# A change to a kernel

A Trainium2 kernel in raw Bass. Each change is traced through the code before it is run; then its result is given, and at the end why.

## The inputs

From the reference program:

~~~python
kernel_name = 'mk_perceiver_d1_seqx_r8_8704a6'
~~~

The reference program's inputs, by name, type and shape:

~~~text
x: float32 [1, 64, 256]
ctx_2048: float32 [1, 6272, 256]
L0_xattn_Wq: float32 [256, 256]
L0_xattn_Wk: float32 [256, 256]
L0_xattn_Wv: float32 [256, 256]
L0_attn_wq_codes: float32 [256, 2048]
L0_attn_wq_scales: float32 [8, 2048]
L0_attn_bq: float32 [2048]
L0_attn_wk_codes: float32 [256, 2048]
L0_attn_wk_scales: float32 [8, 2048]
L0_attn_bk: float32 [2048]
L0_attn_wv_codes: float32 [256, 2048]
L0_attn_wv_scales: float32 [8, 2048]
L0_attn_bv: float32 [2048]
L0_attn_wo_codes: float32 [2048, 256]
L0_attn_wo_scales: float32 [64, 256]
L0_attn_bo: float32 [256]
L0_ffn_gate_w: float32 [8, 256]
L0_ffn_gate_bias: float32 [8]
L0_ffn_shared_gw: float32 [704, 256]
L0_ffn_shared_dw: float32 [256, 352]
L0_ffn_up_w: float32 [8, 352, 256]
L0_ffn_down_w: float32 [8, 256, 176]
~~~

## The kernel

This version passes the check below. Parts that the changes do not touch are left out, as marked.

~~~python
from contextlib import ExitStack
import concourse.bass as bass
from concourse import mybir
F32 = mybir.dt.float32
F32R = mybir.dt.float32r
F16 = mybir.dt.float16
U32 = mybir.dt.uint32
ACT = mybir.ActivationFunctionType
ALU = mybir.AluOpType
AX_X = mybir.AxisListType.X
P = 128
N = 64
D = 256
DC = D // P
M = 6272
T = M // P
XH, XD = 32, 8
PAIRS = XH // 2
TERMS = 3
ROWS = TERMS * XD
RT = P // 2
PR = 2 * ROWS
KC = PAIRS * RT // P
VW = 2 * XD + 1
CT = 32
CG = P // CT
HALF = N * XH // 2
SH, SD = 16, 128
HJ = SH // 2
HB = HJ // 2
FEAT = SH * SD
QB = 32
WS = 1024
RING = 2
NSL = DC * FEAT // WS
NB = D // QB
NQKV = 3 * NSL
UNITS = 4 * NSL
E, TOPK, H, HS = 8, 2, 176, 352
HC = H // 2
NR = E // 2 + 1
U = 8
PROJ, KV, TR, PV = 5, 4, 3, -1
FIRST, LAST = -(PROJ + 1), T - PV
HEAD = KV
LOOP0 = 1 - PV
ITERS = (T - PROJ - 1 - LOOP0) // U
LOOP1 = LOOP0 + ITERS * U
LAG = 7
DEQ0, DEQ = 3, 3
LN_EPS, RMS_EPS = 1e-5, 1e-6
class Tile:
    def __init__(self, i, c):
        self.i, self.c = i, c
    def ahead(self, k):
        return Tile(self.i, self.c + k)
    def exists(self):
        return self.i is not None or 0 <= self.c < T
    def slot(self, n):
        return self.c % n
    def count(self, per=1, plus=0):
        at = per * self.c + plus
        if self.i is None:
            return at if at > 0 else None
        return self.i * (U * per) + at
    def landed(self):
        n = (self.c // 4 + 1) * 16
        return n if self.i is None else self.i * (16 * U // 4) + n
def steps(engine, body, after):
    for c in range(FIRST, LOOP0):
        body(Tile(None, c))
        if c in after:
            after[c]()
    with engine.Fori(0, ITERS) as i:
        for j in range(U):
            body(Tile(i, LOOP0 + j))
    for c in range(LOOP1, LAST + 1):
        body(Tile(None, c))
def wait(engine, semaphore, count):
    if count is not None:
        engine.wait_ge(semaphore, count)
def perceiver(nc, x, ctx_t, xwq, xwkv, codes, scales, wo_scales, qkv_bias, bo, gate_w, gate_bias,
              up_w, down_w, eye, expert_ids, pair_heads, out):
    with ExitStack() as stack:
        def sb(name, shape, dt=F32):
            return stack.enter_context(nc.sbuf_tensor(name, shape, dt))
        def sem(name):
            return stack.enter_context(nc.semaphore(name))
        once = {}
        def ready(name):
            if name not in once:
                once[name] = sem(name)
            return once[name]
# ... lines 94 to 97 left out
        eps_rms = sb("eps_rms", [P, 1])
# ... lines 99 to 101 left out
        wkv_hi = sb("wkv_hi", [P, DC, 2 * D], F32R)
        wkv_lo = sb("wkv_lo", [P, DC, 2 * D], F32R)
        w_all = sb("w_all", [P, 4 * NSL, WS])
        s_ring = sb("s_ring", [P, RING, WS])
        bias_t = sb("bias_t", [SD, 3, SH])
        bo_sb = sb("bo_sb", [N, D])
        gate_sb = sb("gate_sb", [P, DC, E])
        gb_sb = sb("gb_sb", [P, E])
        up_sb = sb("up_sb", [P, DC, NR, 2, 2 * H])
        dn_sb = sb("dn_sb", [HC, NR, 2, 2, D])
        ctx_f = sb("ctx_f", [P, 4, DC, P])
        ctx_hi = sb("ctx_hi", [P, 2, DC, P], F32R)
        ctx_lo = sb("ctx_lo", [P, 2, DC, P], F32R)
        k_sq = sb("k_sq", [P, 2, D])
        k_ss = sb("k_ss", [P, 2, XH])
        k_ln = sb("k_ln", [P, 2, XH])
        k_r = sb("k_r", [P, 2, XH])
        k_n = sb("k_n", [P, 2, D])
        k12 = sb("k12", [P, 4, PAIRS, RT], F16)
        v_flat = sb("v_flat", [P, 8 * PAIRS * VW])
        v_sb = v_flat[:].rearrange("p (s r v) -> p s r v", s=8, r=PAIRS)
        kT = sb("kT", [P, 4, KC, P], F16)
        q_blk = sb("q_blk", [P, KC, 2, N], F16)
        blk_mask = sb("blk_mask", [P, 2])
        zeros = sb("zeros", [P, 512], F16)
        room = sb("room", [P, 4 * HALF])
        probs = room[:, 0:4 * HALF].rearrange("p (s h n) -> p s h n", s=2, h=2)
# ... lines 129 to 162 left out
        g_sum = sb("g_sum", [P, 2])
        g_we = sb("g_we", [P, E // 2])
        sig, act_g, hid = (room[:, k * NR * H:(k + 1) * NR * H].rearrange("p (r n) -> p r n", n=H) for k in range(3))
        heT = room[0:HC, 3 * NR * H:3 * NR * H + 2 * NR * P].rearrange("p (r s m) -> p r s m", r=NR, s=2)
        ps = stack.enter_context(nc.psum_tensor("ps", [P, 8, 512], F32))
        ps_scores = [ps[:, 0:2, :], ps[:, 2:4, :]]
        ps_kv = [ps[:, 4, :], ps[:, 5, :]]
        ps_o = ps[:, 6, :]
        ps_oT = ps[0:N, 0:2, :].rearrange("p s (r v) -> p s r v", v=CT)
        ps_qk = [[ps[:, 0, :], ps[:, 2, :]], [ps[:, 1, :], ps[:, 3, :]]]
        ps_qkT = [[ps[:, 6, :], ps[:, 0, :]], [ps[:, 7, :], ps[:, 1, :]]]
        ps_v = [ps[:, 4, :], ps[:, 5, :]]
        ps_s = [ps[:, 2 + s, 0:2 * P] for s in range(2)]
        ps_pT = [ps[:, 6 + s, 0:2 * P] for s in range(2)]
        ps_oTh = [[ps[:, 2 * s + b, 0:HB * N].rearrange("p (j n) -> p j n", n=N) for b in range(2)] for s in range(2)]
        ps_wo, ps_down = ps[:, 7, 0:D], ps[:, 6, 0:D]
        ctx_in = [sem(f"ctx_in{k}") for k in range(4)]
        ctx_hi_done, ctx_lo_done = sem("ctx_hi_done"), sem("ctx_lo_done")
        kv_mm, sq_done, ss_done = sem("kv_mm"), sem("sq_done"), sem("ss_done")
        ln_done, r_done, kn_done = sem("ln_done"), sem("r_done"), sem("kn_done")
        k1_done, k2_done, v_done = sem("k1_done"), sem("k2_done"), sem("v_done")
        keys_in = [sem(f"keys_in{k}") for k in range(4)]
        scores_mm, exp_done, pv_done = sem("scores_mm"), sem("exp_done"), sem("pv_done")
        codes_in = [sem(f"codes_in{k}") for k in range(RING)]
        scales_in = [sem(f"scales_in{k}") for k in range(RING)]
# ... lines 188 to 196 left out
        def key_parts(tile):
            return k12[:, tile.slot(4), :, 0:PR].rearrange("p r (h a d) -> p r h a d", h=2, a=TERMS)
        def key_part(tile, a):
            return key_parts(tile)[:, :, :, a, :]
        block = stack.enter_context(nc.Block())
        @block.sync
        def _(sp):
            sp.dma_start(x_sb[:], x).then_inc(ready("x_in"), 16)
            sp.dma_start(wkv_f[:, 1], xwkv[:, 1]).then_inc(ready("wkv_in1"), 16)
            def load(t):
                if t >= 4:
                    sp.wait_ge(ctx_hi_done, t - 3)
                    sp.wait_ge(ctx_lo_done, t - 3)
                sp.dma_start(ctx_f[:, t % 4], ctx_t[t]).then_inc(ctx_in[t % 4], 16)
            def turn(t):
                sp.wait_ge(k2_done, t + 1)
                if t >= 4:
                    sp.wait_ge(scores_mm, 2 * t - 6)
                rows = k12[:, t % 4].rearrange("p r w -> p (r w)")
                sp.dma_start_transpose(kT[:, t % 4], rows).then_inc(keys_in[t % 4], 16)
            def load_codes(u):
                sp.dma_start(w_all[:, u], codes[:, u]).then_inc(codes_in[u % RING], 16)
            def load_scales(u):
                sp.wait_ge(ring_free[u % RING], u // RING + 1)
                if u < NQKV:
                    sp.dma_start(s_ring[:, u % RING, 0:512], scales[u].unsqueeze(0).to_broadcast(
                        [P // NB, NB, 512])).then_inc(scales_in[u % RING], 16)
                else:
                    sp.dma_start(s_ring[:, u % RING], wo_scales[u - NQKV].unsqueeze(0).to_broadcast(
                        [QB, P // QB, WS])).then_inc(scales_in[u % RING], 16)
            def load_round(r):
                sp.dma_start(up_sb[:, :, r], up_w[:, :, r]).then_inc(ready("up_in"), 16)
                sp.dma_start(dn_sb[:, r], down_w[:, r]).then_inc(ready("down_in"), 16)
            small = ((bias_t[:], qkv_bias), (bo_sb[:], bo.to_broadcast([N, D])), (gate_sb[:], gate_w),
                     (gb_sb[:], gate_bias.to_broadcast([P, E])), (iota[:], expert_ids))
            sp.dma_start(wq_sb[:], xwq).then_inc(ready("wq_in"), 16)
            load(1)
            sp.dma_start(blk_mask[:], pair_heads).then_inc(ready("mask_in"), 16)
            for t in range(2, T + LAG):
                if t >= LAG:
# ... lines 237 to 243 left out
                    load_scales(u)
                if 2 <= t < 2 + len(small):
                    dst, src = small[t - 2]
                    sp.dma_start(dst, src).then_inc(ready("small_in"), 16)
            for r in range(NR):
                load_round(r)
            sp.wait_ge(ready("y"), 1)
            sp.dma_start(out, x_sb[:]).then_inc(ready("out_written"), 16)
            sp.wait_ge(ready("out_written"), 16)
        @block.gpsimd
        def _(pool):
            pool.memset(zeros[:], 0.0).then_inc(ready("zeros"), 1)
            pool.memset(q_room[:, :, PR:RT], 0.0).then_inc(ready("pads"), 1)
            pool.memset(k12[:, :, :, PR:RT], 0.0).then_inc(ready("pads"), 1)
            pool.memset(v_sb[:, :, :, VW - 1], 1.0).then_inc(ready("v_ones"), 1)
            for k in range(RING):
                pool.memset(s_ring[0:1, k, 0:1], 0.0).then_inc(ring_free[k], 1)
            pool.wait_ge(ready("eye_in"), 16)
            nc.gpsimd.tensor_copy(ident16[:], ident[:]).then_inc(ready("ident16"), 1)
            def dequantise(u):
                pool.wait_ge(codes_in[u % RING], (u // RING + 1) * 16)
                pool.wait_ge(scales_in[u % RING], (u // RING + 1) * 16)
                if u < NQKV:
                    w = w_all[:, u].rearrange("p (c n) -> p c n", c=DC)
                    s = s_ring[:, u % RING, 0:512].unsqueeze(1).to_broadcast([P, DC, 512])
                else:
                    w, s = w_all[:, u], s_ring[:, u % RING]
                nc.gpsimd.tensor_tensor(w, w, s, ALU.mult).then_inc(ring_free[u % RING], 1)
            for c in range(FIRST, LAST + 1):
                t = Tile(None, c)
                split, keys = t.ahead(PROJ + 1), t.ahead(TR)
                if split.exists():
                    wait(pool, ctx_hi_done, split.count(plus=1))
                    nc.gpsimd.tensor_tensor(ctx_lo[:, split.slot(2)], ctx_f[:, split.slot(4)],
                                            ctx_hi[:, split.slot(2)].bitcast(F32),
                                            ALU.subtract).then_inc(ctx_lo_done, 1)
                if keys.exists():
                    wait(pool, k1_done, keys.count(plus=1))
                    nc.gpsimd.tensor_tensor(
                        key_part(keys, 2),
                        k_n[:, keys.slot(2)].rearrange("p (r h d) -> p r h d", h=2, d=XD),
                        key_part(keys, 0), ALU.subtract).then_inc(k2_done, 1)
                u, piece = divmod(c - DEQ0, DEQ)
                if 0 <= u < UNITS and piece == 0:
                    dequantise(u)
        def layernorm_act(act, name):
            act.wait_ge(ready(name + "_stats"), 2)
            nc.scalar.activation(rs[:, 0:1], mv[:, 1:2], ACT.Ln, bias=eps_ln[0:N]).then_inc(ready(name + "_ln"), 1)
            act.wait_ge(ready(name + "_ln"), 1)
            nc.scalar.activation(rs[:, 1:2], rs[:, 0:1], ACT.Exp, scale=-0.5).then_inc(ready(name + "_r"), 1)
        @block.scalar
        def _(act):
            nc.scalar.preload_act_table_set("natural_log_exp_and_others")
            act.dma_start(wkv_f[:, 0], xwkv[:, 0]).then_inc(ready("wkv_in0"), 16)
            act.dma_start(ident[:], eye).then_inc(ready("eye_in"), 16)
            act.dma_start(ctx_f[:, 0], ctx_t[0]).then_inc(ctx_in[0], 16)
            act.wait_ge(ready("eps_set"), 2)
            layernorm_act(act, "ln1")
            def rounded_weights(c):
                act.wait_ge(ready(f"wkv_in{c}"), 16)
                nc.scalar.activation(wkv_hi[:, c], wkv_f[:, c], ACT.Copy).then_inc(ready(f"wkv_hi{c}"), 1)
            rounded_weights(0)
            act.wait_ge(ctx_in[0], 16)
            nc.scalar.activation(ctx_hi[:, 0], ctx_f[:, 0], ACT.Copy).then_inc(ctx_hi_done, 1)
            rounded_weights(1)
            def queries_copied():
                act.wait_ge(ready("q_mm"), 1)
                nc.scalar.activation(q_f[:], ps[0:N, 0, 0:D], ACT.Copy).then_inc(ready("q_copied"), 1)
                act.wait_ge(ready("q_copied"), 1)
                nc.scalar.activation(q_sq[:], q_f[:], ACT.Square).then_inc(ready("q_sq"), 1)
            def queries_rms():
                act.wait_ge(ready("q_ss"), 1)
                nc.scalar.activation(q_ss[:, 1], q_ss[:, 0], ACT.Ln, bias=eps_rms[0:N],
                                     scale=1.0 / XD).then_inc(ready("q_ln"), 1)
                act.wait_ge(ready("q_ln"), 1)
                nc.scalar.activation(q_ss[:, 2], q_ss[:, 1], ACT.Exp, scale=-0.5).then_inc(ready("q_r"), 1)
            def exps(t, half):
                wait(act, scores_mm, t.count(2, half + 1))
                wait(act, pv_done, t.count(2, half - 3))
                nc.scalar.activation(probs[:, t.slot(2), half], ps_scores[half].rearrange("p b n -> p (b n)"),
                                     ACT.Exp).then_inc(exp_done, 1)
            def step(t):
                if t.exists():
                    exps(t, 0)
                r = t.ahead(KV)
                if r.exists():
                    a = r.slot(2)
                    wait(act, kv_mm, r.count(plus=1))
                    wait(act, ss_done, r.count(plus=-1))
                    nc.scalar.activation(k_sq[:, a], ps_kv[a][:, 0:D], ACT.Square).then_inc(sq_done, 1)
                if r.i is None and 0 <= r.c < HEAD:
                    nc.scalar.activation(v_sb[:, r.slot(8), :, 0:2 * XD], ps_kv[r.slot(2)][:, D:2 * D].rearrange("p (r v) -> p r v", v=2 * XD),
                                         ACT.Copy).then_inc(v_done, 1)
                if t.exists():
                    exps(t, 1)
                if r.exists():
                    wait(act, ss_done, r.count(plus=1))
                    nc.scalar.activation(k_ln[:, a], k_ss[:, a], ACT.Ln, bias=eps_rms[:],
                                         scale=1.0 / XD).then_inc(ln_done, 1)
                    wait(act, ln_done, r.count(plus=1))
                    wait(act, kn_done, r.count(plus=-1))
                    nc.scalar.activation(k_r[:, a], k_ln[:, a], ACT.Exp, scale=-0.5).then_inc(r_done, 1)
            steps(act, step, {-4: queries_copied, -3: queries_rms})
            layernorm_act(act, "ln2")
            for s in range(2):
                act.wait_ge(qk_mm, 2 * s + 1)
                nc.scalar.activation(qk_sb[:, 0, s], ps_qk[0][s], ACT.Copy).then_inc(q_out, 1)
                act.wait_ge(qk_mm, 2 * s + 2)
                nc.scalar.activation(qk_sb[:, 1, s], ps_qk[1][s], ACT.Copy).then_inc(k_out, 1)
            for s in range(2):
                pairs = slice(2 * s, 2 * s + 2)
                act.wait_ge(att_shifted, s + 1)
                nc.scalar.activation(s_p[:, pairs], s_p[:, pairs], ACT.Exp, scale=float(SD) ** -0.5).then_inc(att_exp, 1)
                act.wait_ge(v_mm, s + 1)
                nc.scalar.activation(v_tok[:, s * 512:(s + 1) * 512], ps_v[s], ACT.Copy).then_inc(v_out, 1)
                act.wait_ge(pT_mm, s + 1)
                nc.scalar.activation(pT[:, pairs], ps_pT[s].rearrange("p (i m) -> p i m", m=P),
                                     ACT.Copy).then_inc(pT_out, 1)
            layernorm_act(act, "ln3")
            act.wait_ge(ready("gate_mm"), 1)
            nc.scalar.activation(g_sc[:], ps[:, 6, 0:E], ACT.Sigmoid).then_inc(ready("gate_scores"), 1)
            def hidden_out(r):
                act.wait_ge(hT_mm, r + 1)
                nc.scalar.activation(heT[:, r], ps[0:HC, r, 0:2 * P].rearrange("p (s m) -> p s m", s=2),
                                     ACT.Copy).then_inc(hT_out, 1)
            for r in range(NR):
                act.wait_ge(up_mm, r + 1)
                nc.scalar.activation(sig[:, r], ps[:, r, 0:H], ACT.Sigmoid).then_inc(sig_done, 1)
                if r >= 2:
                    hidden_out(r - 2)
# ... lines 374 to 396 left out
        def _(dve):
# ... lines 398 to 401 left out
            for c in range(DC):
                dve.wait_ge(ready(f"wkv_hi{c}"), 1)
                nc.vector.tensor_tensor(wkv_lo[:, c], wkv_f[:, c], wkv_hi[:, c].bitcast(F32), ALU.subtract).then_inc(
                    ready(f"wkv_lo{c}"), 1)
            dve.wait_ge(ready("ln1_hT_mm"), 1)
            nc.vector.tensor_copy(hT[:], ps[:, 5, 0:DC * N].rearrange("p (c n) -> p c n", c=DC)).then_inc(
                ready("ln1_hT"), 1)
            qn = q_n[:].rearrange("p (h d) -> p h d", d=XD)
            qp = q_n[:].rearrange("p (r h d) -> p r h d", h=2, d=XD)
            def queries_squared():
                dve.wait_ge(ready("q_sq"), 1)
                nc.vector.tensor_reduce(q_ss[:, 0], q_sq[:].rearrange("p (h d) -> p h d", d=XD), AX_X,
                                        ALU.add).then_inc(ready("q_ss"), 1)
            def queries_split():
                dve.wait_ge(ready("q_r"), 1)
                nc.vector.scalar_tensor_tensor(
                    qn, q_f[:].rearrange("p (h d) -> p h d", d=XD), float(XD) ** -0.5,
                    q_ss[:, 2].unsqueeze(2).to_broadcast([N, XH, XD]), ALU.mult, ALU.mult).then_inc(
                    ready("q_n"), 1)
                dve.wait_ge(ready("q_n"), 1)
                for a in (0, 2):
                    nc.vector.tensor_copy(q_parts[:, :, :, a, :], qp).then_inc(ready("q_parts"), 1)
                dve.wait_ge(ready("q_parts"), 2)
                nc.vector.tensor_tensor(q_parts[:, :, :, 1, :], qp, q_parts[:, :, :, 0, :],
                                        ALU.subtract).then_inc(ready("q_parts"), 1)
            def queries_placed():
                dve.wait_ge(ready("qT_mm"), 1)
                dve.wait_ge(ready("mask_in"), 16)
                q_t = ps[:, 1, :].bitcast(F16)[:, 0:KC * N].rearrange("p (c n) -> p c n", c=KC)
                for s in range(2):
                    nc.vector.tensor_scalar(q_blk[:, :, s], q_t, blk_mask[:, s:s + 1], None,
                                            ALU.mult).then_inc(ready("q_blk"), 1)
            def split_context(t):
                split = t.ahead(PROJ + 1)
                if split.i is None and split.c == 0:
                    return
                if split.exists():
                    a = split.slot(4)
                    n = (split.c // 4 + 1) * 16
                    dve.wait_ge(ctx_in[a], n if split.i is None else split.i * (16 * U // 4) + n)
                    if split.i is None and split.c == 1:
                        dve.wait_ge(ctx_hi_done, 1)
                    wait(dve, kv_mm, split.count(plus=-1))
                    nc.vector.tensor_copy(ctx_hi[:, split.slot(2)], ctx_f[:, a]).then_inc(ctx_hi_done, 1)
            def keys_summed(r):
                wait(dve, sq_done, r.count(plus=1))
                wait(dve, ln_done, r.count(plus=-1))
                nc.vector.tensor_reduce(k_ss[:, r.slot(2)], k_sq[:, r.slot(2)].rearrange(
                    "p (h d) -> p h d", d=XD), AX_X, ALU.add).then_inc(ss_done, 1)
            def values_copied(r):
                wait(dve, kv_mm, r.count(plus=1))
                wait(dve, pv_done, r.count(2, -10))
                if r.i is None and r.c == HEAD:
                    dve.wait_ge(v_done, HEAD)
                nc.vector.tensor_copy(
                    v_sb[:, r.slot(8), :, 0:2 * XD],
                    ps_kv[r.slot(2)][:, D:2 * D].rearrange("p (r v) -> p r v", v=2 * XD)).then_inc(v_done, 1)
            def keys_scaled(r):
                kn = k_n[:, r.slot(2)].rearrange("p (h d) -> p h d", d=XD)
                wait(dve, r_done, r.count(plus=1))
                wait(dve, k2_done, r.count(plus=-1))
                nc.vector.tensor_tensor(
                    kn, ps_kv[r.slot(2)][:, 0:D].rearrange("p (h d) -> p h d", d=XD),
                    k_r[:, r.slot(2)].unsqueeze(2).to_broadcast([P, XH, XD]), ALU.mult).then_inc(kn_done, 1)
                wait(dve, kn_done, r.count(plus=1))
                back = r.ahead(-4)
                if back.exists():
                    dve.wait_ge(keys_in[back.slot(4)], back.landed())
                pairs = k_n[:, r.slot(2)].rearrange("p (r h d) -> p r h d", h=2, d=XD)
                nc.vector.tensor_copy(key_parts(r)[:, :, :, 0:2, :], pairs.unsqueeze(3).to_broadcast(
                    [P, PAIRS, 2, 2, XD])).then_inc(k1_done, 1)
            def step(t):
                r = t.ahead(KV)
                if r.i is None and r.c < HEAD:
                    if r.exists():
                        keys_summed(r)
                    split_context(t)
                    if r.exists():
                        keys_scaled(r)
                else:
                    split_context(t)
                    if r.exists():
                        keys_summed(r)
                        values_copied(r)
                        keys_scaled(r)
            steps(dve, step, {-4: queries_squared, -3: queries_split, -2: queries_placed})
            dve.wait_ge(pv_done, 2 * T)
            nc.vector.tensor_copy(o_sb[:], ps_o).then_inc(ready("o_sb"), 1)
            dve.wait_ge(ready("oT_cross"), 1)
            nc.vector.reciprocal(o_den[:], ps_oT[:, :, :, VW - 1]).then_inc(ready("o_den"), 1)
            dve.wait_ge(ready("o_den"), 1)
            for h in range(2):
                nc.vector.tensor_tensor(
                    o_cat[:, :, h, :], ps_oT[:, h, :, h * XD:(h + 1) * XD],
                    o_den[:, h].unsqueeze(2).to_broadcast([N, PAIRS, XD]), ALU.mult).then_inc(ready("o_cat"), 1)
            dve.wait_ge(ready("o_cat"), 2)
            nc.vector.tensor_tensor(x1[:], x_sb[:], o_cat[:].rearrange("p r h d -> p (r h d)"), ALU.add).then_inc(
# ... lines 499 to 503 left out
            dve.wait_ge(ready("ln2_hT_mm"), 1)
            nc.vector.tensor_copy(hT[:], ps[:, 5, 0:DC * N].rearrange("p (c n) -> p c n", c=DC)).then_inc(
                ready("ln2_hT"), 1)
            def turned(w, s, turned_mm):
                dve.wait_ge(turned_mm, s + 1)
                heads = slice(s * HB, (s + 1) * HB)
                nc.vector.tensor_tensor(
                    qkT[:, w, heads], ps_qkT[w][s].rearrange("p (j b n) -> p j b n", j=HB, b=2),
                    bias_t[:, w].rearrange("p (b j) -> p j b", b=2)[:, heads].unsqueeze(3).to_broadcast([SD, HB, 2, N]),
                    ALU.add).then_inc(biased, 1)
            def shifted(s):
                sc = ps_s[s].rearrange("p (i b k) -> p i b k", i=2, b=2)
                pairs = slice(2 * s, 2 * s + 2)
                dve.wait_ge(att_mm, s + 1)
                nc.vector.tensor_reduce(s_max[:, pairs], sc, AX_X, ALU.max).then_inc(att_max, 1)
                dve.wait_ge(att_max, s + 1)
                nc.vector.tensor_tensor(s_p[:, pairs], sc, s_max[:, pairs].unsqueeze(3).to_broadcast([P, 2, 2, N]),
                                        ALU.subtract).then_inc(att_shifted, 1)
            def normalised(s):
                pairs = slice(2 * s, 2 * s + 2)
                dve.wait_ge(att_exp, s + 1)
                nc.vector.tensor_reduce(s_sum[:, pairs], s_p[:, pairs], AX_X, ALU.add).then_inc(att_sum, 1)
                dve.wait_ge(att_sum, s + 1)
                nc.vector.reciprocal(s_inv[:, pairs], s_sum[:, pairs]).then_inc(att_inv, 1)
                dve.wait_ge(att_inv, s + 1)
                nc.vector.tensor_tensor(s_p[:, pairs], s_p[:, pairs], s_inv[:, pairs].unsqueeze(3).to_broadcast(
                    [P, 2, 2, N]), ALU.mult).then_inc(att_p, 1)
            def values_out(s):
                heads = slice(s * HB, (s + 1) * HB)
                dve.wait_ge(oT_mm, s + 1)
                for b in range(2):
                    nc.vector.tensor_tensor(
                        oT[:, b, heads], ps_oTh[s][b],
                        bias_t[:, 2, b * HJ + s * HB:b * HJ + (s + 1) * HB].unsqueeze(2).to_broadcast([SD, HB, N]),
                        ALU.add).then_inc(oT_out, 1)
# ... lines 539 to 560 left out
            def link(i):
                route[0] += 1
                i.then_inc(r, 1)
                dve.wait_ge(r, route[0])
# ... lines 565 to 593 left out
        def _(pe):
            def transpose_h(name):
                pe.wait_ge(ready(name + "_h"), 1)
                for c in range(DC):
                    last = nc.tensor.transpose(ps[:, 5, c * N:(c + 1) * N], h_sb[:, c * P:(c + 1) * P],
                                               ident[0:N, 0:N])
                last.then_inc(ready(name + "_hT_mm"), 1)
            def keep_busy(n):
                for _ in range(n):
                    nc.tensor.matmul(ps[:, 3, :], zeros[:, 0:P], zeros[:], start=True, stop=True, skip_group_check=True)
            def contract(dst, rhs, **flags):
                for c in range(DC):
                    last = nc.tensor.matmul(dst, hT[:, c, :], rhs(c), start=(c == 0), stop=(c == DC - 1))
                return last
# ... lines 608 to 612 left out
            def queries_mm():
                pe.wait_ge(ready("wq_in"), 16)
                pe.wait_ge(ready("ln1_hT"), 1)
                contract(ps[0:N, 0, 0:D], lambda c: wq_sb[:, c, :]).then_inc(ready("q_mm"), 1)
            def queries_turned():
# ... lines 618 to 624 left out
                last.then_inc(ready("qT_mm"), 1)
            def scores(t, half):
                if half == 0:
                    if t.i is None and t.c == 0:
                        pe.wait_ge(ready("q_blk"), 2)
                        pe.wait_ge(ready("v_ones"), 1)
                    pe.wait_ge(keys_in[t.slot(4)], t.landed())
                wait(pe, exp_done, t.count(2, half - 1))
                for k in range(PAIRS // 2):
                    r = half * PAIRS // 2 + k
                    e, at = k % 2, k // 2 * P
                    rows = slice(e * RT, e * RT + PR)
                    last = nc.tensor.matmul(ps_scores[half][:, e, at:at + P], kT[rows, t.slot(4), r // 2],
                                            q_blk[rows, r // 2].rearrange("p h n -> p (h n)"), start=(k < 2),
                                            stop=(k >= PAIRS // 2 - 2), skip_group_check=True)
                last.then_inc(scores_mm, 1)
            def values(t, half):
                wait(pe, exp_done, t.count(2, half + 1))
                if half == 0:
                    wait(pe, v_done, t.count(plus=1))
                for k in range(PAIRS // 2):
                    r = half * PAIRS // 2 + k
                    j, g = r % CG, r // CG
                    at = k % 2 * 512 + k // 2 * P
                    last = nc.tensor.matmul(ps_o[CT * j:CT * j + VW, g * P:(g + 1) * P], v_sb[:, t.slot(8), r],
                                            probs[:, t.slot(2), half, at:at + P], start=False,
                                            stop=False, skip_group_check=True)
                last.then_inc(pv_done, 1)
            def step(t):
                pv, kv = t.ahead(PV), t.ahead(PROJ)
                for half in range(2):
                    if t.exists():
                        scores(t, half)
                for half in range(2):
                    if pv.exists():
                        values(pv, half)
                if kv.exists():
                    wait(pe, ctx_hi_done, kv.count(plus=1))
                    wait(pe, v_done, kv.count(plus=-1))
                    wait(pe, kn_done, kv.count(plus=-1))
                    a = kv.slot(2)
                    for c in range(DC):
                        if kv.i is None and kv.c == 0:
                            pe.wait_ge(ready(f"wkv_hi{c}"), 1)
                        nc.tensor.matmul(ps_kv[a], ctx_hi[:, a, c], wkv_hi[:, c], start=(c == 0), stop=False)
                        if kv.i is None and kv.c == 0:
                            pe.wait_ge(ready(f"wkv_lo{c}"), 1)
                        nc.tensor.matmul(ps_kv[a], ctx_hi[:, a, c], wkv_lo[:, c], start=False, stop=False)
                    wait(pe, ctx_lo_done, kv.count(plus=1))
                    for c in range(DC):
                        last = nc.tensor.matmul(ps_kv[a], ctx_lo[:, a, c], wkv_hi[:, c], start=False, stop=(c == DC - 1))
                    last.then_inc(kv_mm, 1)
            steps(pe, step, {-5: queries_mm, -2: queries_turned})
            pe.wait_ge(ready("o_sb"), 1)
            for h in range(2):
                for g in range(CG):
                    at = g * P + h * N
                    last = nc.tensor.transpose(ps[0:N, h, g * P:(g + 1) * P], o_sb[:, at:at + N], ident[:])
            last.then_inc(ready("oT_cross"), 1)
# ... lines 684 to 688 left out
            def project(dst, w, s):
                for c in range(DC):
                    for b in range(2):
                        last = nc.tensor.matmul(dst[b * N:(b + 1) * N], hT[:, c, :],
                                                w_all[:, 3 * (2 * b + s) + w, c * 512:(c + 1) * 512],
                                                start=(c == 0), stop=(c == DC - 1), skip_group_check=True)
                return last
            def turn_heads(w, s, copied, done):
                pe.wait_ge(copied, s + 1)
                for j in range(HB):
                    last = nc.tensor.transpose(ps_qkT[w][s][:, j * P:(j + 1) * P],
                                               qk_sb[:, w, s, j * SD:(j + 1) * SD], ident[:])
                last.then_inc(done, 1)
# ... lines 702 to 710 left out
            def turn_probs(s):
                pe.wait_ge(att_p, s + 1)
                for i in range(2):
                    last = nc.tensor.transpose(ps_pT[s][:, i * P:(i + 1) * P],
                                               s_p[:, 2 * s + i].rearrange("p b k -> p (b k)"), ident[:])
                last.then_inc(pT_mm, 1)
# ... lines 717 to 727 left out
            def join_heads(s):
                pe.wait_ge(oT_out, 2 * s + 2)
                for j in range(s * HB, (s + 1) * HB):
                    for b in range(2):
                        last = nc.tensor.matmul(ps_wo[b * N:(b + 1) * N], oT[:, b, j], wo[:, b * HJ + j],
                                                start=(j == 0), stop=(j == HJ - 1), skip_group_check=True)
                return last
# ... lines 735 to 763 left out
            def go_up(r):
                for c in range(DC):
                    for a in range(2):
                        last = nc.tensor.matmul(ps[a * N:(a + 1) * N, r, 0:2 * H], hT[:, c, :], up_sb[:, c, r, a],
                                                start=(c == 0), stop=(c == DC - 1), skip_group_check=True)
                last.then_inc(up_mm, 1)
            def turn_hidden(r):
                pe.wait_ge(hid_done, r + 1)
                for s in range(2):
                    last = nc.tensor.transpose(ps[0:HC, r, s * P:(s + 1) * P], hid[:, r, s * HC:(s + 1) * HC], ident[:])
                last.then_inc(hT_mm, 1)
            def go_down(r):
                pe.wait_ge(hT_out, r + 1)
                for s in range(2):
                    for a in range(2):
                        last = nc.tensor.matmul(ps_down[a * N:(a + 1) * N], heT[:, r, s, a * N:(a + 1) * N],
                                                dn_sb[:, r, a, s], start=(r == 0 and s == 0),
                                                stop=(r == NR - 1 and s == 1), skip_group_check=True)
                return last
# ... lines 783 to 795 left out
def kernel(x, ctx_2048, L0_xattn_Wq, L0_xattn_Wk, L0_xattn_Wv, L0_attn_wq_codes, L0_attn_wq_scales,
# ... lines 797 to 803 left out
    def rows(w):
        w = np.asarray(w)
        return w.reshape(NB, DC, P // NB, w.shape[1]).transpose(2, 0, 1, 3).reshape(P, DC, w.shape[1])
    wkv = np.concatenate([np.asarray(L0_xattn_Wk), np.asarray(L0_xattn_Wv)])
    wkv = wkv.reshape(XH, XD, 2, D).transpose(2, 0, 1, 3).reshape(2 * D, D)
    def v_cols(w):
        w = np.asarray(w)
        return w.reshape(-1, SH, P // QB, QB).transpose(0, 1, 3, 2).reshape(w.shape)
# ... lines 812 to 826 left out
    arrays = {
# ... lines 828 to 843 left out
        "expert_ids": np.tile(np.arange(E, dtype=np.float32), (P, 1)),
# ... lines 845 to 848 left out
    args = [nc.dram_tensor(n, a.shape, mybir.dt.from_np(a.dtype), kind="ExternalInput").ap()
            for n, a in arrays.items()]
    out = nc.dram_tensor("out", (N, D), F32, kind="ExternalOutput").ap()
# ... lines 852 to 855 left out
~~~

## The check

Each version is built for the chip and then run in the instruction-level simulator with its race detector on. The run must end, and the outputs must be finite and agree with the reference within bounds. A version can fail by a data race, a semaphore race, a deadlock, NaN or inf, wrong values, a read of memory that it has not written, or a refusal by the build. The simulator fills memory that was never written with NaN and refuses most reads of bytes that still belong to an earlier tile.

## Change 1, to the kernel above

~~~diff
--- before.py
+++ after.py
@@ -39,15 +39,16 @@
 E, TOPK, H, HS = 8, 2, 176, 352
 HC = H // 2
 NR = E // 2 + 1
-U = 8
-PROJ, KV, TR, PV = 5, 4, 3, -1
-FIRST, LAST = -(PROJ + 1), T - PV
-HEAD = KV
-LOOP0 = 1 - PV
-ITERS = (T - PROJ - 1 - LOOP0) // U
+U = 12
+SPLIT, PROJ, KV, TR = 9, 7, 6, 4
+FIRST, LAST = -SPLIT, T
+HEAD = 6
+LOOP0 = 4
+ITERS = (T - SPLIT - LOOP0) // U
 LOOP1 = LOOP0 + ITERS * U
-LAG = 7
-DEQ0, DEQ = 3, 3
+LAG = 9
+DEQ0, DEQ = 2, 3
+BANKS, VALUES = 3, 12
 LN_EPS, RMS_EPS = 1e-5, 1e-6
 class Tile:
     def __init__(self, i, c):
@@ -58,6 +59,17 @@
         return self.i is not None or 0 <= self.c < T
     def slot(self, n):
         return self.c % n
+    def is_odd(self):
+        return self.c % 2 == 1
+    def is_first(self, n):
+        return self.i is None and self.c < n
+    def batch(self, plus=0):
+        if self.i is None and self.c < 2:
+            return self.c + 1 + plus if self.c + 1 + plus > 0 else None
+        at = self.c // 2 + 2 + plus
+        if self.i is None:
+            return at if at > 0 else None
+        return self.i * (U // 2) + at
     def count(self, per=1, plus=0):
         at = per * self.c + plus
         if self.i is None:
@@ -108,18 +120,18 @@
         gate_sb = sb("gate_sb", [P, DC, E])
         gb_sb = sb("gb_sb", [P, E])
         up_sb = sb("up_sb", [P, DC, NR, 2, 2 * H])
-        dn_sb = sb("dn_sb", [HC, NR, 2, 2, D])
         ctx_f = sb("ctx_f", [P, 4, DC, P])
-        ctx_hi = sb("ctx_hi", [P, 2, DC, P], F32R)
-        ctx_lo = sb("ctx_lo", [P, 2, DC, P], F32R)
+        ctx_hi = sb("ctx_hi", [P, 4, DC, P], F32R)
+        ctx_lo = sb("ctx_lo", [P, 4, DC, P], F32R)
         k_sq = sb("k_sq", [P, 2, D])
-        k_ss = sb("k_ss", [P, 2, XH])
-        k_ln = sb("k_ln", [P, 2, XH])
-        k_r = sb("k_r", [P, 2, XH])
-        k_n = sb("k_n", [P, 2, D])
+        k_ss = sb("k_ss", [P, 2, 2, XH])
+        k_ln = sb("k_ln", [P, 2, 2, XH])
+        k_r = sb("k_r", [P, 2, 2, XH])
+        k_n = sb("k_n", [P, 4, D])
         k12 = sb("k12", [P, 4, PAIRS, RT], F16)
-        v_flat = sb("v_flat", [P, 8 * PAIRS * VW])
-        v_sb = v_flat[:].rearrange("p (s r v) -> p s r v", s=8, r=PAIRS)
+        late = sb("late", [P, NR * 4 * D])
+        dn_sb = late[0:HC, :].rearrange("p (r a s d) -> p r a s d", r=NR, a=2, s=2)
+        v_sb = late[:, 0:VALUES * PAIRS * VW].rearrange("p (s r v) -> p s r v", s=VALUES, r=PAIRS)
         kT = sb("kT", [P, 4, KC, P], F16)
         q_blk = sb("q_blk", [P, KC, 2, N], F16)
         blk_mask = sb("blk_mask", [P, 2])
@@ -166,7 +178,7 @@
         heT = room[0:HC, 3 * NR * H:3 * NR * H + 2 * NR * P].rearrange("p (r s m) -> p r s m", r=NR, s=2)
         ps = stack.enter_context(nc.psum_tensor("ps", [P, 8, 512], F32))
         ps_scores = [ps[:, 0:2, :], ps[:, 2:4, :]]
-        ps_kv = [ps[:, 4, :], ps[:, 5, :]]
+        ps_kv = [ps[:, 4, :], ps[:, 5, :], ps[:, 7, :]]
         ps_o = ps[:, 6, :]
         ps_oT = ps[0:N, 0:2, :].rearrange("p s (r v) -> p s r v", v=CT)
         ps_qk = [[ps[:, 0, :], ps[:, 2, :]], [ps[:, 1, :], ps[:, 3, :]]]
@@ -226,6 +238,7 @@
                         [QB, P // QB, WS])).then_inc(scales_in[u % RING], 16)
             def load_round(r):
                 sp.dma_start(up_sb[:, :, r], up_w[:, :, r]).then_inc(ready("up_in"), 16)
+            def load_down(r):
                 sp.dma_start(dn_sb[:, r], down_w[:, r]).then_inc(ready("down_in"), 16)
             small = ((bias_t[:], qkv_bias), (bo_sb[:], bo.to_broadcast([N, D])), (gate_sb[:], gate_w),
                      (gb_sb[:], gate_bias.to_broadcast([P, E])), (iota[:], expert_ids))
@@ -247,6 +260,9 @@
                     sp.dma_start(dst, src).then_inc(ready("small_in"), 16)
             for r in range(NR):
                 load_round(r)
+            sp.wait_ge(pv_done, 2 * T)
+            for r in range(NR):
+                load_down(r)
             sp.wait_ge(ready("y"), 1)
             sp.dma_start(out, x_sb[:]).then_inc(ready("out_written"), 16)
             sp.wait_ge(ready("out_written"), 16)
@@ -271,17 +287,17 @@
                 nc.gpsimd.tensor_tensor(w, w, s, ALU.mult).then_inc(ring_free[u % RING], 1)
             for c in range(FIRST, LAST + 1):
                 t = Tile(None, c)
-                split, keys = t.ahead(PROJ + 1), t.ahead(TR)
+                split, keys = t.ahead(SPLIT), t.ahead(TR)
                 if split.exists():
                     wait(pool, ctx_hi_done, split.count(plus=1))
-                    nc.gpsimd.tensor_tensor(ctx_lo[:, split.slot(2)], ctx_f[:, split.slot(4)],
-                                            ctx_hi[:, split.slot(2)].bitcast(F32),
+                    nc.gpsimd.tensor_tensor(ctx_lo[:, split.slot(4)], ctx_f[:, split.slot(4)],
+                                            ctx_hi[:, split.slot(4)].bitcast(F32),
                                             ALU.subtract).then_inc(ctx_lo_done, 1)
                 if keys.exists():
                     wait(pool, k1_done, keys.count(plus=1))
                     nc.gpsimd.tensor_tensor(
                         key_part(keys, 2),
-                        k_n[:, keys.slot(2)].rearrange("p (r h d) -> p r h d", h=2, d=XD),
+                        k_n[:, keys.slot(4)].rearrange("p (r h d) -> p r h d", h=2, d=XD),
                         key_part(keys, 0), ALU.subtract).then_inc(k2_done, 1)
                 u, piece = divmod(c - DEQ0, DEQ)
                 if 0 <= u < UNITS and piece == 0:
@@ -322,28 +338,43 @@
                 wait(act, pv_done, t.count(2, half - 3))
                 nc.scalar.activation(probs[:, t.slot(2), half], ps_scores[half].rearrange("p b n -> p (b n)"),
                                      ACT.Exp).then_inc(exp_done, 1)
+            def squares(r):
+                wait(act, kv_mm, r.count(plus=1))
+                wait(act, ss_done, r.count(plus=-1))
+                nc.scalar.activation(k_sq[:, r.slot(2)], ps_kv[r.slot(BANKS)][:, 0:D], ACT.Square).then_inc(sq_done, 1)
+            def values_first(r):
+                nc.scalar.activation(
+                    v_sb[:, r.slot(VALUES), :, 0:2 * XD],
+                    ps_kv[r.slot(BANKS)][:, D:2 * D].rearrange("p (r v) -> p r v", v=2 * XD),
+                    ACT.Copy).then_inc(v_done, 1)
+            def keys_rms(r, first, last):
+                a = r.slot(4) // 2
+                wait(act, ss_done, r.count(plus=1))
+                nc.scalar.activation(k_ln[:, a, first:last + 1], k_ss[:, a, first:last + 1], ACT.Ln, bias=eps_rms[:],
+                                     scale=1.0 / XD).then_inc(ln_done, 1)
+                wait(act, ln_done, r.batch())
+                wait(act, kn_done, r.count(plus=-3 - last))
+                nc.scalar.activation(k_r[:, a, first:last + 1], k_ln[:, a, first:last + 1], ACT.Exp,
+                                     scale=-0.5).then_inc(r_done, 1)
             def step(t):
+                r = t.ahead(KV)
                 if t.exists():
                     exps(t, 0)
-                r = t.ahead(KV)
-                if r.exists():
-                    a = r.slot(2)
-                    wait(act, kv_mm, r.count(plus=1))
-                    wait(act, ss_done, r.count(plus=-1))
-                    nc.scalar.activation(k_sq[:, a], ps_kv[a][:, 0:D], ACT.Square).then_inc(sq_done, 1)
-                if r.i is None and 0 <= r.c < HEAD:
-                    nc.scalar.activation(v_sb[:, r.slot(8), :, 0:2 * XD], ps_kv[r.slot(2)][:, D:2 * D].rearrange("p (r v) -> p r v", v=2 * XD),
-                                         ACT.Copy).then_inc(v_done, 1)
-                if t.exists():
+                if t.exists() and not t.is_odd():
                     exps(t, 1)
                 if r.exists():
-                    wait(act, ss_done, r.count(plus=1))
-                    nc.scalar.activation(k_ln[:, a], k_ss[:, a], ACT.Ln, bias=eps_rms[:],
-                                         scale=1.0 / XD).then_inc(ln_done, 1)
-                    wait(act, ln_done, r.count(plus=1))
-                    wait(act, kn_done, r.count(plus=-1))
-                    nc.scalar.activation(k_r[:, a], k_ln[:, a], ACT.Exp, scale=-0.5).then_inc(r_done, 1)
-            steps(act, step, {-4: queries_copied, -3: queries_rms})
+                    squares(r)
+                    if r.is_first(HEAD):
+                        values_first(r)
+                if t.exists() and t.is_odd():
+                    exps(t, 1)
+                if r.exists() and r.is_first(2):
+                    keys_rms(r, r.c, r.c)
+                elif r.exists() and r.is_odd():
+                    keys_rms(r, 0, 1)
+                elif r.i is None and r.c == T - 1:
+                    keys_rms(r, 0, 0)
+            steps(act, step, {-6: queries_copied, -5: queries_rms})
             layernorm_act(act, "ln2")
             for s in range(2):
                 act.wait_ge(qk_mm, 2 * s + 1)
@@ -432,59 +463,63 @@
                     nc.vector.tensor_scalar(q_blk[:, :, s], q_t, blk_mask[:, s:s + 1], None,
                                             ALU.mult).then_inc(ready("q_blk"), 1)
             def split_context(t):
-                split = t.ahead(PROJ + 1)
+                split = t.ahead(SPLIT)
                 if split.i is None and split.c == 0:
                     return
                 if split.exists():
                     a = split.slot(4)
-                    n = (split.c // 4 + 1) * 16
-                    dve.wait_ge(ctx_in[a], n if split.i is None else split.i * (16 * U // 4) + n)
+                    dve.wait_ge(ctx_in[a], split.landed())
                     if split.i is None and split.c == 1:
                         dve.wait_ge(ctx_hi_done, 1)
-                    wait(dve, kv_mm, split.count(plus=-1))
-                    nc.vector.tensor_copy(ctx_hi[:, split.slot(2)], ctx_f[:, a]).then_inc(ctx_hi_done, 1)
+                    wait(dve, kv_mm, split.count(plus=-3))
+                    nc.vector.tensor_copy(ctx_hi[:, a], ctx_f[:, a]).then_inc(ctx_hi_done, 1)
             def keys_summed(r):
                 wait(dve, sq_done, r.count(plus=1))
-                wait(dve, ln_done, r.count(plus=-1))
-                nc.vector.tensor_reduce(k_ss[:, r.slot(2)], k_sq[:, r.slot(2)].rearrange(
+                wait(dve, ln_done, r.batch(-2))
+                nc.vector.tensor_reduce(k_ss[:, r.slot(4) // 2, r.slot(2)], k_sq[:, r.slot(2)].rearrange(
                     "p (h d) -> p h d", d=XD), AX_X, ALU.add).then_inc(ss_done, 1)
             def values_copied(r):
                 wait(dve, kv_mm, r.count(plus=1))
-                wait(dve, pv_done, r.count(2, -10))
+                wait(dve, pv_done, r.count(2, -16))
                 if r.i is None and r.c == HEAD:
                     dve.wait_ge(v_done, HEAD)
                 nc.vector.tensor_copy(
-                    v_sb[:, r.slot(8), :, 0:2 * XD],
-                    ps_kv[r.slot(2)][:, D:2 * D].rearrange("p (r v) -> p r v", v=2 * XD)).then_inc(v_done, 1)
+                    v_sb[:, r.slot(VALUES), :, 0:2 * XD],
+                    ps_kv[r.slot(BANKS)][:, D:2 * D].rearrange("p (r v) -> p r v", v=2 * XD)).then_inc(v_done, 1)
             def keys_scaled(r):
-                kn = k_n[:, r.slot(2)].rearrange("p (h d) -> p h d", d=XD)
-                wait(dve, r_done, r.count(plus=1))
-                wait(dve, k2_done, r.count(plus=-1))
+                kn = k_n[:, r.slot(4)].rearrange("p (h d) -> p h d", d=XD)
+                wait(dve, r_done, r.batch())
+                wait(dve, k2_done, r.count(plus=-3))
                 nc.vector.tensor_tensor(
-                    kn, ps_kv[r.slot(2)][:, 0:D].rearrange("p (h d) -> p h d", d=XD),
-                    k_r[:, r.slot(2)].unsqueeze(2).to_broadcast([P, XH, XD]), ALU.mult).then_inc(kn_done, 1)
+                    kn, ps_kv[r.slot(BANKS)][:, 0:D].rearrange("p (h d) -> p h d", d=XD),
+                    k_r[:, r.slot(4) // 2, r.slot(2)].unsqueeze(2).to_broadcast([P, XH, XD]),
+                    ALU.mult).then_inc(kn_done, 1)
+            def keys_rounded(r):
                 wait(dve, kn_done, r.count(plus=1))
                 back = r.ahead(-4)
                 if back.exists():
                     dve.wait_ge(keys_in[back.slot(4)], back.landed())
-                pairs = k_n[:, r.slot(2)].rearrange("p (r h d) -> p r h d", h=2, d=XD)
+                pairs = k_n[:, r.slot(4)].rearrange("p (r h d) -> p r h d", h=2, d=XD)
                 nc.vector.tensor_copy(key_parts(r)[:, :, :, 0:2, :], pairs.unsqueeze(3).to_broadcast(
                     [P, PAIRS, 2, 2, XD])).then_inc(k1_done, 1)
             def step(t):
                 r = t.ahead(KV)
-                if r.i is None and r.c < HEAD:
-                    if r.exists():
-                        keys_summed(r)
+                if r.exists() and r.is_first(HEAD):
+                    keys_summed(r)
                     split_context(t)
-                    if r.exists():
-                        keys_scaled(r)
                 else:
                     split_context(t)
                     if r.exists():
                         keys_summed(r)
                         values_copied(r)
-                        keys_scaled(r)
-            steps(dve, step, {-4: queries_squared, -3: queries_split, -2: queries_placed})
+                if r.exists() and (r.is_first(2) or (r.i is None and r.c == T - 1)):
+                    keys_scaled(r)
+                    keys_rounded(r)
+                elif r.exists() and r.is_odd():
+                    for k in (r.ahead(-1), r):
+                        keys_scaled(k)
+                        keys_rounded(k)
+            steps(dve, step, {-6: queries_squared, -5: queries_split, -4: queries_placed})
             dve.wait_ge(pv_done, 2 * T)
             nc.vector.tensor_copy(o_sb[:], ps_o).then_inc(ready("o_sb"), 1)
             dve.wait_ge(ready("oT_cross"), 1)
@@ -646,35 +681,59 @@
                     r = half * PAIRS // 2 + k
                     j, g = r % CG, r // CG
                     at = k % 2 * 512 + k // 2 * P
-                    last = nc.tensor.matmul(ps_o[CT * j:CT * j + VW, g * P:(g + 1) * P], v_sb[:, t.slot(8), r],
+                    last = nc.tensor.matmul(ps_o[CT * j:CT * j + VW, g * P:(g + 1) * P], v_sb[:, t.slot(VALUES), r],
                                             probs[:, t.slot(2), half, at:at + P], start=False,
                                             stop=False, skip_group_check=True)
                 last.then_inc(pv_done, 1)
+            def project_first(j):
+                for c in range(DC):
+                    pe.wait_ge(ctx_hi_done, 1)
+                    pe.wait_ge(ready(f"wkv_hi{c}"), 1)
+                    nc.tensor.matmul(ps_kv[0], ctx_hi[:, 0, c], wkv_hi[:, c], start=(c == 0), stop=False)
+                    pe.wait_ge(ready(f"wkv_lo{c}"), 1)
+                    nc.tensor.matmul(ps_kv[0], ctx_hi[:, 0, c], wkv_lo[:, c], start=False, stop=False)
+                pe.wait_ge(ctx_lo_done, 1)
+                for c in range(DC):
+                    last = nc.tensor.matmul(ps_kv[0], ctx_lo[:, 0, c], wkv_hi[:, c], start=False, stop=(c == DC - 1))
+                last.then_inc(kv_mm, 1)
+            top, low = slice(0, P // 2), slice(P // 2, P)
+            def project_halves(j):
+                upper, lower = j, j.ahead(-1)
+                if lower.i is None and lower.c == 0:
+                    lower = Tile(None, -1)
+                if upper.exists():
+                    wait(pe, ctx_hi_done, upper.count(plus=1))
+                    wait(pe, ctx_lo_done, upper.count(plus=1))
+                    wait(pe, v_done, upper.count(plus=1 - BANKS))
+                    wait(pe, kn_done, upper.count(plus=1 - BANKS))
+                terms = [(x, w, c) for x, w in ((ctx_hi, wkv_hi), (ctx_hi, wkv_lo), (ctx_lo, wkv_hi)) for c in range(DC)]
+                for k, (x, w, c) in enumerate(terms):
+                    if upper.exists():
+                        nc.tensor.matmul(ps_kv[upper.slot(BANKS)], x[top, upper.slot(4), c], w[top, c],
+                                         start=(k == 0), stop=False, skip_group_check=True)
+                    if lower.exists():
+                        last = nc.tensor.matmul(ps_kv[lower.slot(BANKS)], x[low, lower.slot(4), c], w[low, c],
+                                                start=False, stop=(k == len(terms) - 1), skip_group_check=True)
+                if lower.exists():
+                    last.then_inc(kv_mm, 1)
             def step(t):
-                pv, kv = t.ahead(PV), t.ahead(PROJ)
-                for half in range(2):
+                j, before = t.ahead(PROJ), t.ahead(-1)
+                if t.exists():
+                    scores(t, 0)
+                if t.exists() and not t.is_odd():
+                    scores(t, 1)
+                if j.i is None and j.c == 0:
+                    project_first(j)
+                elif j.exists() or j.ahead(-1).exists():
+                    project_halves(j)
+                if t.is_odd():
                     if t.exists():
-                        scores(t, half)
-                for half in range(2):
-                    if pv.exists():
-                        values(pv, half)
-                if kv.exists():
-                    wait(pe, ctx_hi_done, kv.count(plus=1))
-                    wait(pe, v_done, kv.count(plus=-1))
-                    wait(pe, kn_done, kv.count(plus=-1))
-                    a = kv.slot(2)
-                    for c in range(DC):
-                        if kv.i is None and kv.c == 0:
-                            pe.wait_ge(ready(f"wkv_hi{c}"), 1)
-                        nc.tensor.matmul(ps_kv[a], ctx_hi[:, a, c], wkv_hi[:, c], start=(c == 0), stop=False)
-                        if kv.i is None and kv.c == 0:
-                            pe.wait_ge(ready(f"wkv_lo{c}"), 1)
-                        nc.tensor.matmul(ps_kv[a], ctx_hi[:, a, c], wkv_lo[:, c], start=False, stop=False)
-                    wait(pe, ctx_lo_done, kv.count(plus=1))
-                    for c in range(DC):
-                        last = nc.tensor.matmul(ps_kv[a], ctx_lo[:, a, c], wkv_hi[:, c], start=False, stop=(c == DC - 1))
-                    last.then_inc(kv_mm, 1)
-            steps(pe, step, {-5: queries_mm, -2: queries_turned})
+                        scores(t, 1)
+                    for v in (before, t):
+                        for half in range(2):
+                            if v.exists():
+                                values(v, half)
+            steps(pe, step, {-7: queries_mm, -4: queries_turned})
             pe.wait_ge(ready("o_sb"), 1)
             for h in range(2):
                 for g in range(CG):
~~~

### Trace

1. Hunks in order.
- Constants: U=12, SPLIT=9, PROJ=7, KV=6, TR=4, FIRST=-9, LAST=49, HEAD=6, LOOP0=4, ITERS=(49-9-4)//12=3, LOOP1=40, LAG=9, DEQ0=2, BANKS=3, VALUES=12.
- `Tile`: new `is_odd`, `is_first`, `batch`.
- SBUF: `ctx_hi`, `ctx_lo`, `k_n` get 4 slots; `k_ss`, `k_ln`, `k_r` become [2,2,XH]; `late` holds both `dn_sb` and a 12-slot `v_sb`.
- PSUM: `ps_kv` gains bank 7.
- SP: `load_down` moves behind `pv_done >= 2*T`.
- Pool: slot(4) indices, SPLIT.
- ACT: `squares`, `values_first`, paired `keys_rms`; `exps(t, 1)` placed by parity.
- DVE: new counts; `keys_scaled`/`keys_rounded` in pairs.
- PE: `project_first`, `project_halves` (64-row halves, tiles j and j-1); `values` only on odd steps, for `before` and `t`.

2. Constants. T=6272/128=49, tiles 0..48. The loop covers c=4..39; U=12 is a multiple of 2, 3, 4 and 12, so slots and parity are fixed per unrolled position. Largest in-loop split tile is 39+9=48, which exists. `landed()` steps by 16·12//4=48 per trip, three uses of each slot. At LAST=49 (odd) `before`=48 gets its `values`, so `pv_done` reaches 98. Dequantise: NSL=4, UNITS=16, last at c=2+45=47, inside the range.

3. `batch`. Tile 0→1, tile 1→2, tiles 2,3→3, tiles 4,5→4, tile 47→25, tile 48→26. ACT increments `ln_done`/`r_done` at r=0, 1, each odd r 3..47, and 48: 2+23+1=26. In the loop r.c=10 gives 7, plus 6 per trip; tile 22 gives 13 either way. The counts agree.

4. Does ACT stall inside the new order? Step t=0 (even): PE issues `scores(0,0)`, `scores(0,1)`, `project_halves(7)` (upper 7, lower 6). Upper 7 needs `v_done`, `kn_done >= 5`; tiles 4 and 5 were scaled at DVE step -1. `kv_mm` becomes 7 and `squares(6)` runs. Step t=1: PE `scores(1,0)` needs `exp_done >= 1`, `project_halves(8)` needs `kn_done >= 6`, present; `scores(1,1)` needs `exp_done >= 2`; `values(0,·)`, `values(1,·)` need up to 4, met by ACT `exps(1,1)`, whose `pv_done` count is 0 (no wait). Step t=2: `exps(2,0)` needs `pv_done >= 1`, given in PE step 1. `project_halves(9)` needs `kn_done >= 7`, from DVE step 1, which needs `r_done` from `keys_rms(7)` in ACT step 1, after `exps(1,1)`, which needs only PE step 1. `values_copied(r)` needs `pv_done >= 2r-16`: r=10 needs 4, given in PE step 1. `keys_in` for tile t needs `turn(t)`; lines 237 to 243 that place it with LAG are left out. The printed waits form no cycle.

5. Head ordering. PE step -7: `project_first`, then `queries_mm` needs `ln1_hT`, issued by DVE before its steps. ACT step -6 `squares(0)` needs `kv_mm >= 1`, met. PE step -6 issues only upper 1 into bank 5 (lower 0 is replaced by tile -1). Bank 5 earlier held `transpose_h`, read by DVE before `ln1_hT`, which `queries_mm` waited for. Step -5: upper 2 to bank 7, lower 1 to bank 5, `kv_mm`=2. `ctx_hi` slot reuse: `split.count(plus=-3)`: tile s waits `kv_mm >= s-3`, the completion of tile s-4's lower half, the last reader of that slot; the Pool write of `ctx_lo` follows through `ctx_hi_done`. Closed by that wait.

6. Accumulation flags. Upper half k=0 has `start=True` over all 128 output partitions, clearing and setting the whole bank; the lower half adds with `start=False` one step later. No other `start=True` lands in that bank between them: uppers j+1 uses another bank. The sum over 128 rows is complete.

7. Do two row tiles write one bank? `x[top,...]` is row tile 0, `x[low,...]` row tile 64. Within `project_halves` upper and lower go to banks of j and j-1, distinct. Across calls: upper j (rows 0-63) writes bank j%3 at step t, lower j (rows 64-127) writes the same bank at step t+1. The Trainium skill, "PSUM — Partial Sum Buffer", states that different row tiles may not access one bank at once and software must synchronise them; in-order issue does not exclude overlap, since row-tiled matmuls run concurrently. What lies between:
- Step -6: six matmuls upper 1 into bank 5, rows 0-63, with no semaphore increment (`lower` does not exist). No hook follows (`after` has -7 and -4).
- Step -5: waits `ctx_hi_done >= 3`, `ctx_lo_done >= 3`; `v_done` and `kn_done` counts are 2-2=0, so none. Then upper 2 into bank 7, then lower 1 into bank 5, rows 64-127, as the second matmul after upper 1's last.
- `ctx_hi_done >= 3` comes from DVE `split_context` at step -7, whose `kv_mm` count is negative; it depends on no PE work of step -6.
So nothing makes lower 1 wait for upper 1's completion: two TensorE writes from different row tiles into bank 5 without a semaphore.

8. The same in steady state. Step -4: upper 3 waits `v_done`, `kn_done >= 1`, which derive from `kv_mm >= 1` only; lower 2 into bank 7 is unordered against upper 2. At even t, upper j=t+7 waits `kn_done >= j-2`, scaled together with tile j-2 after `r_done` for tile j-2, which needs `kv_mm >= j-1`; that increment is on the last matmul of the call holding upper j-1, so lower j-1 is ordered. At odd t, upper j waits for tile j-3, whose chain reaches only `kv_mm >= j-2`; `scores(t,0)` waits `exp_done >= 2t-1`, i.e. `exps(t-1,0)`, dependent on scores issued before the projection. Unordered again on every other step.

9. Cross-engine reads of `ps_kv`. ACT `squares(r)` against DVE `values_copied(r)`: the latter follows `keys_summed(r)`, which waits `sq_done >= r+1`. In the head, `values_first(r)` precedes `keys_rms` on ACT, and `keys_scaled` waits `r_done`, as in-queue successors with their own waits; same shape for r=0..5. `keys_scaled(r-1)` reads another bank than `squares(r+1)` unless (r+1)-(r-1)≡0 mod 3, which is false; `squares(r+2)` shares with r-1 but its projection waited `kn_done >= r`.

10. `late`. Size 5·4·256=5120 floats; `v_sb` needs 12·16·17=3264, fits. `load_down` follows `pv_done >= 98`, the last reader; DVE and ACT writes precede through `v_done`; the ones memset through `v_ones`. Slot reuse: tile r overwrites r-12, needing `pv_done >= 2r-22`; 2r-16 is stronger. The `down_in` wait on PE is left out; the count of five DMAs is unchanged.

11. Space. Growth per partition: ctx +4096 B, `k_n` +2048, statistics +768, minus `v_flat` 8704; net lower. Bank 7's later users (`ps_qkT`, `ps_pT`, `ps_wo`) come after the loop.

12. Weighing. Counts, slots and flags close, and no deadlock follows from the printed waits. The fault met first is step 7: upper 1 and lower 1 write bank 5 from different row tiles with no semaphore between them, at step -5, and it recurs. The forecast is a PSUM bank race; a pass remains possible if the detector accepts the intervening matmul as order.

Verdict before the run: it fails with a data race (chance of passing: 30 in 100).

### Result

The version failed with a data race.

~~~text
PsumBankConflict: PSUM bank conflict (core 0): PE WRITE(ps) and the earlier PE WRITE(ps) both use PSUM bank 5, partitions 0-31, and nothing orders them: the earlier instruction is PE instruction #26 and engine PE is only synchronized with PE instructions through #12. PSUM collision: two Tensor Engine matmuls from different row tiles (stationary operands at SBUF partitions 0 and 64, tiling mode 64x128) write the same PSUM bank quadrant (partitions 0-127 and 0-127) without ordering. The PE array runs different row tiles of one tiling mode concurrently; on trn2 this is NRT error 1004 (PSUM_COLLISION) at 4 or more fp32 columns per matmul and silently wrong sums at 1-2 columns.
Prior Instruction I-1784 :  PE Matmult out=[dt.float32@ps_set+2560:[[4096, 128], [1, 512]]] in=[dt.float32r@wkv_hi_set+512:[[1024, 64], [1, 512]], dt.float32r@ctx_lo_set+384:[[1024, 64], [1, 128]]] start_tensor_calc=False stop_tensor_calc=False tile_size=(64, 128) tile_position=(0, 0) 
Current Instruction I-1788 :  PE Matmult out=[dt.float32@ps_set+2560:[[4096, 128], [1, 512]]] in=[dt.float32r@wkv_hi_set+65536:[[1024, 64], [1, 512]], dt.float32r@ctx_hi_set+65792:[[1024, 64], [1, 128]]] start_tensor_calc=False stop_tensor_calc=False tile_size=(64, 128) tile_position=(64, 0) 
~~~

## Trying a fix

Step 7 found it. The earlier write, `ctx_lo_set+384`, is upper 1's sixth matmul (slot 1, c=1); the current one, `ctx_hi_set+65792`, is lower 1's first (partition 64, slot 1, c=0). Both use bank 5. PE must wait for each upper half's completion before its lower half, steady-state steps included.

~~~diff
--- before.py
+++ after.py
@@ -707,9 +707,13 @@
                     wait(pe, v_done, upper.count(plus=1 - BANKS))
                     wait(pe, kn_done, upper.count(plus=1 - BANKS))
+                if lower.exists():
+                    wait(pe, ready("upper_mm"), lower.count())
                 terms = [(x, w, c) for x, w in ((ctx_hi, wkv_hi), (ctx_hi, wkv_lo), (ctx_lo, wkv_hi)) for c in range(DC)]
                 for k, (x, w, c) in enumerate(terms):
                     if upper.exists():
-                        nc.tensor.matmul(ps_kv[upper.slot(BANKS)], x[top, upper.slot(4), c], w[top, c],
-                                         start=(k == 0), stop=False, skip_group_check=True)
+                        half_mm = nc.tensor.matmul(ps_kv[upper.slot(BANKS)], x[top, upper.slot(4), c], w[top, c],
+                                                   start=(k == 0), stop=False, skip_group_check=True)
+                        if k == len(terms) - 1:
+                            half_mm.then_inc(ready("upper_mm"), 1)
                     if lower.exists():
                         last = nc.tensor.matmul(ps_kv[lower.slot(BANKS)], x[low, lower.slot(4), c], w[low, c],
~~~

Upper 1 raises `upper_mm` to 1, upper j to j, since tile 0 uses `project_first`. Lower j waits for j, which the previous call supplied, so no cycle arises; twelve uppers per trip match `count()`. Upper j's own increment follows the wait. Reuse of a bank by upper j+3 is already ordered through `kn_done`. The new cost is one semaphore. The residual risk is a second fault hidden behind this one, chiefly in left-out lines such as 237 to 243. Chance of passing: 82 in 100.

The patched version passed the check.

The pass confirms that ordering each lower half behind its upper half removes the conflict; the patched version was not run on a chip. The patch cures the fault and keeps the split halves. In the even steady-state steps of step 8 the wait on `kn_done` already gave this order, so the new wait adds none there. The wait stands before upper j's first matmul, so that one is held back too; just before the first lower matmul would do.

## Why change 1 failed

The rule comes from the Trainium skill, "PSUM — Partial Sum Buffer": different row tiles must not access one bank at once, and software must order them. The earlier kernel contracted all 128 rows per matmul, so its projection had no row tiles. One increment suffices, since the Trainium skill, "TensorE: Matmul & The Clock Gate", states that matmuls finish in program order. By the message a chip is exposed too: at 512 columns an overlap raises error 1004.

The trace in hindsight. Step 7 decided it, with the exact pair of writes. The result settles step 12's doubt: the one bank 7 matmul between them does not count as order. The recurrences of step 8 were not reported separately, as the check stopped at the first conflict; the patched version orders every lower half from tile 1 on. Step 4 (placement of `turn`), step 10 (the `down_in` wait) and step 11 (other users of bank 7) rested on left-out lines; the patched version clears them in the simulator only.

To carry over. When matmuls from different row tiles of one tiling mode write the same PSUM bank quadrant, as row halves that accumulate do, check that the later one is ordered after the earlier one's completion, by a semaphore directly, by a chain of waits through another engine or by an explicit drain. Test the first tiles, where waits with counts of 0 or less drop out, and both parities of a paired loop.
